# A change to a kernel

A Trainium2 kernel in Tile. Each change is traced through the code before it is run; then its result is given, and at the end why.

## The inputs

From the reference program:

~~~python
kernel_name = 'mk_hybrid_d2_jaxref_r8_632e92'
~~~

The reference program's inputs, by name, type and shape:

~~~text
L0_attn_a_X: float32 [2, 1024, 256]
L0_attn_a_Wq: float32 [256, 512]
L0_attn_a_Wk: float32 [256, 256]
L0_attn_a_Wv: float32 [256, 256]
L0_attn_a_Wo: float32 [512, 256]
L0_attn_b_Wq: float32 [256, 256]
L0_attn_b_Wk: float32 [256, 64]
L0_attn_b_Wv: float32 [256, 64]
L0_attn_b_Wproj: float32 [256, 256]
L0_ffn_W1: float32 [512, 256]
L0_ffn_b1: float32 [512]
L0_ffn_W2: float32 [512, 512]
L0_ffn_b2: float32 [512]
L0_ffn_W3: float32 [256, 512]
L0_ffn_b3: float32 [256]
L1_attn_a_Wq: float32 [256, 512]
L1_attn_a_Wk: float32 [256, 128]
L1_attn_a_Wv: float32 [256, 64]
L1_attn_a_Wo: float32 [256, 256]
L1_attn_a_lq1: float32 [16, 16]
L1_attn_a_lq2: float32 [16, 16]
L1_attn_a_lk1: float32 [16, 16]
L1_attn_a_lk2: float32 [16, 16]
L1_attn_a_rms_w: float32 [16]
L1_attn_b_Wq: float32 [256, 256]
L1_attn_b_Wk: float32 [256, 256]
L1_attn_b_Wv: float32 [256, 256]
L1_attn_b_Wo: float32 [256, 256]
L1_attn_b_Wbeta: float32 [256, 16]
L1_attn_b_ln_w: float32 [16, 16]
L1_attn_b_ln_b: float32 [16, 16]
L1_attn_b_Wg1: float32 [256, 16]
L1_attn_b_Wg2: float32 [16, 256]
L1_attn_b_norm_w: float32 [256]
L1_ffn_gate_W_packed: int32 [2048, 128]
L1_ffn_gate_scales: float32 [2048, 8]
L1_ffn_up_W_packed: int32 [2048, 128]
L1_ffn_up_scales: float32 [2048, 8]
L1_ffn_down_W_packed: int32 [256, 1024]
L1_ffn_down_scales: float32 [256, 64]
~~~

## The kernel

This version passes the check below. Parts that the changes do not touch are left out, as marked.

~~~python
import math
from contextlib import ExitStack
import numpy as np
import concourse.bass as bass
import concourse.tile as tile
from concourse import mybir
from concourse.masks import make_identity
F32 = mybir.dt.float32
I32 = mybir.dt.int32
BF16 = mybir.dt.bfloat16
AF = mybir.ActivationFunctionType
ALU = mybir.AluOpType
# ... lines 13 to 15 left out
B, T, C = 2, 1024, 256
NT = B * T
P = 128
NTT = NT // P
NB = T // P
# ... lines 21 to 30 left out
class Net:
    def __init__(self, ctx, tc, ins):
        self.tc, self.nc, self.ins = tc, tc.nc, ins
        self._flip = 0
        self.const = ctx.enter_context(tc.tile_pool(name="const", bufs=1))
# ... lines 36 to 42 left out
    def make_constants(self):
        nc, const = self.nc, self.const
        self.ident = const.tile([P, P], F32, name="ident")
        make_identity(nc, self.ident)
# ... lines 47 to 61 left out
        nc.vector.tensor_copy(self.ident_h, self.ident)
        nc.vector.tensor_copy(self.neg_h, self.neg)
        nc.vector.tensor_scalar(
            self.negT_h, self.tri, 1.0, -NEG, ALU.subtract, ALU.mult
# ... lines 66 to 77 left out
        at = 0
# ... lines 79 to 89 left out
    def load_rope(self, pool, name, d):
        t = pool.tile([P, 2, NB, d], F32, name=name)
        self.nc.scalar.dma_start(t, self.ins[name])
        return t[:, 0], t[:, 1]
    def copy(self, out, in_, scale=None):
        self._flip ^= 1
        if self._flip:
            if scale is None:
                self.nc.scalar.copy(out, in_)
            else:
                self.nc.scalar.activation(out, in_, AF.Copy, scale=scale)
        elif scale is None:
            self.nc.vector.tensor_copy(out, in_)
        else:
            self.nc.vector.tensor_scalar_mul(out, in_, scale)
    def layernorm_T(self, pool, work, psum, by_parity=False):
        nc = self.nc
        xT = pool.tile([P, 2, NT], F32, name="xnT")
        for b in range(B):
            st = work.tile([P, NB, 6], F32, tag="ln_st", name="ln_st")
            mv = work.tile([P, NB, 2], F32, tag="ln_mv", name="ln_mv")
            rstd = work.tile([P, NB], F32, tag="ln_rstd", name="ln_rstd")
            for i in range(NB):
                nc.vector.bn_stats(st[:, i, :], self.x[:, b * NB + i, :])
                nc.vector.bn_aggr(mv[:, i, :], st[:, i, :])
            nc.scalar.activation(rstd, mv[:, :, 1], AF.Sqrt, bias=self.eps[1e-5])
            nc.vector.reciprocal(rstd, rstd)
            for i in range(0, NB, 2):
                pt = psum.tile([P, 2, 2 * P], F32, tag="ln_t", name="ln_t")
                for j in range(2):
                    xn = work.tile([P, C], F32, tag="ln_xn", name="ln_xn")
                    nc.vector.tensor_scalar(
                        xn, self.x[:, b * NB + i + j, :], mv[:, i + j, 0:1],
                        rstd[:, i + j : i + j + 1], ALU.subtract, ALU.mult,
                    )
                    for kc in range(2):
                        src = xn[:, kc::2] if by_parity else xn[:, kc * P : (kc + 1) * P]
                        nc.tensor.transpose(pt[:, kc, j * P : (j + 1) * P], src, self.ident)
                t0 = (b * NB + i) * P
                self.copy(xT[:, :, t0 : t0 + 2 * P], pt)
        return xT
    def rsqrt(self, work, x, scale, add, tag):
        nc = self.nc
        y, z, w, n = (
            work.tile(list(x.shape), F32, tag=f"{tag}_{k}", name=f"rsq_{k}") for k in "yzwn"
        )
        k = (1024.0 / 27.0) ** 2
        nc.vector.tensor_scalar(n, x, k * scale, k * add, ALU.mult, ALU.add)
        nc.vector.tensor_scalar(
            y.bitcast(I32), n.bitcast(I32), -0.5, 1597463007.0, ALU.mult, ALU.add
        )
        nc.vector.tensor_tensor(z, y, y, ALU.mult)
        nc.vector.tensor_tensor(w, z, n, ALU.mult)
        nc.vector.scalar_tensor_tensor(z, w, -10.0 / 3.0, w, ALU.add, ALU.mult)
        nc.vector.scalar_tensor_tensor(y, z, 5.0, y, ALU.add, ALU.mult)
        nc.vector.tensor_tensor(z, y, y, ALU.mult)
# ... lines 146 to 164 stand in the diff
        nc = self.nc
        for b in range(B):
            for kc in range(2):
                src = xn[:, b, kc::2] if by_parity else xn[:, b, kc * P : (kc + 1) * P]
                nc.tensor.transpose(pt[:, kc, b * P : (b + 1) * P], src, self.ident)
        xT = work.tile([P, 2, B * P], F32, tag="xT", name="xT")
        nc.scalar.activation(xT, pt, AF.Copy, scale=-1.0)
        return xT
    def project(self, out, xT, tt, w, lo, hi):
        n = w.shape[1]
        for kc in range(n):
            self.nc.tensor.matmul(
                out, xT[:, kc, tt * P : (tt + 1) * P], w[:, kc, lo:hi],
                start=(kc == 0), stop=(kc == n - 1),
            )
    def add_projected(self, psum, work, y, i, tt, wo, bufs, bufs_t):
        nc = self.nc
        n = wo.shape[1]
        pt = psum.tile([P, 4, P], F32, tag="tp", name="yt_ps", bufs=bufs_t)
        for j in range(n):
            nc.tensor.transpose(pt[:, j, :], y[:, i, j * P : (j + 1) * P], self.ident)
        yT = work.tile([P, n, P], F32, tag="yT", name="yT")
        self.copy(yT, pt[:, 0:n, :])
        po = psum.tile([P, C], F32, tag="proj", name="po", bufs=bufs)
        for j in range(n):
            nc.tensor.matmul(po, yT[:, j, :], wo[:, j, :], start=(j == 0), stop=(j == n - 1))
        nc.vector.tensor_tensor(self.x[:, tt, :], self.x[:, tt, :], po, ALU.add)
    def rope(self, work, src, heads, d, cos, sin, halves, adds, tag):
        nc = self.nc
        t1 = work.tile([P, heads, d], F32, tag=f"{tag}1", name="rope1", bufs=1)
        t2 = work.tile([P, heads, d], F32, tag=f"{tag}2", name="rope2", bufs=1)
        s3 = src.rearrange("p (h d) -> p h d", d=d)
        nc.vector.tensor_tensor(
            t1, s3, cos.unsqueeze(1).to_broadcast([P, heads, d]), ALU.mult
        )
        for j in range(2):
            if halves:
                here = slice(j * d // 2, (j + 1) * d // 2)
                there = slice((1 - j) * d // 2, (2 - j) * d // 2)
            else:
                here, there = slice(j, d, 2), slice(1 - j, d, 2)
            nc.vector.tensor_tensor(
                t2[:, :, here], s3[:, :, there],
                sin[:, here].unsqueeze(1).to_broadcast([P, heads, d // 2]), ALU.mult,
# ... lines 209 to 211 left out
    def attn_a(self, w, wo, cos, sin):
        nc, tc = self.nc, self.tc
        with ExitStack() as ctx:
            big = ctx.enter_context(tc.tile_pool(name="a_big", bufs=1))
            work = ctx.enter_context(tc.tile_pool(name="a_work", bufs=2))
            with tc.tile_pool(name="a_ps_ln", bufs=2, space=PSUM) as ps:
                xT = self.layernorm_T(big, work, ps)
            ps = ctx.enter_context(tc.tile_pool(name="a_ps", bufs=1, space=PSUM))
# ... lines 220 to 224 left out
            for b in range(B):
                kT = big.tile([P, 2, T], F32, tag="kT", name="kT", bufs=2)
                v = big.tile([P, NB, 8, 32], F32, tag="v", name="v", bufs=2)
                for c in range(2):
                    inputs, next_rounds, next_outs = self.attn_a_chunk(pools, b, c, kT, v)
# ... lines 230 to 232 left out
    def attn_a_chunk(self, pools, b, c, kT, v):
        nc = self.nc
        ps, big, work, xT, w, wo, cos, sin, ones = pools
        NH, NKV, HD = 16, 8, 32
        qT = big.tile([P, 2, 2, 512], F32, tag="qT", name="qT", bufs=2)
        yT = big.tile([P, 4, 512], F32, tag="yT", name="yT", bufs=2)
        roped = {}
        def psum(name):
            return ps.tile([P, 2, 512], F32, tag="sc", name=name, bufs=3)
        def project(j):
            i = 4 * c + j
            pp = psum("pp")
            pq, pkv = pp[:, 0, :], pp[:, 1, :]
            self.project(pq, xT, b * NB + i, w, 0, 512)
            self.project(pkv, xT, b * NB + i, w, 512, 1024)
            qr = work.tile([P, 2, 2, 4, HD], F32, tag="qr", name="qr")
            kr = work.tile([P, NKV, HD], F32, tag="kr", name="kr")
            self.rope(work, pq, NH, HD, cos[:, i, :], sin[:, i, :], True,
                      [(qr[:, u].rearrange("p r s d -> p s r d"),
                        lambda t, u=u: t[:, 8 * u : 8 * u + 8, :].rearrange(
                            "p (s r) d -> p s r d", r=2)) for u in range(2)], "rq")
            self.rope(work, pkv[:, 0:256], NKV, HD, cos[:, i, :], sin[:, i, :], True,
                      [(kr, lambda t: t)], "rq")
            nc.scalar.copy(v[:, i], pkv[:, 256:512].rearrange("p (h d) -> p h d", d=HD))
            roped[j] = qr, kr
        def transpose(j):
            i = 4 * c + j
            qr, kr = roped[j]
            pt = psum("t_ps").rearrange("p a (n q) -> p (a n) q", q=P)
            for n in range(4):
                nc.tensor.transpose(pt[:, n, :], qr[:, n // 2, n % 2], self.ident)
            for u in range(2):
                nc.tensor.transpose(pt[:, 4 + u, :], kr[:, 4 * u : 4 * u + 4, :], self.ident)
            nc.scalar.copy(
                qT.rearrange("p u r t -> p (u r) t")[:, :, j * P : (j + 1) * P], pt[:, 0:4]
            )
            nc.vector.tensor_copy(kT[:, :, i * P : (i + 1) * P], pt[:, 4:6, :])
# ... lines 270 to 272 left out
        def scores(n):
            u, r, kb = order[n]
            q0 = max(512 * c, kb * P)
            m, off = 512 * (c + 1) - q0, q0 - 512 * c
            pr = work.tile([P, 4, 512], F32, tag="pr", name="pr", bufs=3)
            tiles = [psum("s") for _ in range(2)]
            for s in range(4):
                rows = slice(32 * s, 32 * s + 32)
                nc.tensor.matmul(
                    tiles[s // 2][:, s % 2, 0:m], kT[rows, u, kb * P : (kb + 1) * P],
                    qT[rows, u, r, off:512], start=True, stop=True,
                )
            for h in range(2):
                th = work.tile([P, 2, 512], F32, tag="th", name="th")
                nc.scalar.activation(
                    th[:, :, 0:m], tiles[h][:, :, 0:m], AF.Tanh, scale=1.0 / (16.0 * 50.0)
                )
                nc.scalar.activation(
                    pr[:, 2 * h : 2 * h + 2, off:512], th[:, :, 0:m], AF.Exp, scale=50.0
                )
                if kb >= 4 * c:
                    d = pr[:, 2 * h : 2 * h + 2, off : off + P]
                    nc.gpsimd.tensor_tensor(
                        d, d, self.tri.unsqueeze(1).to_broadcast([P, 2, P]), ALU.mult
                    )
            probs[n] = pr, off
        def weigh(n):
            u, r, kb = order[n]
            pr, off = probs.pop(n)
            if kb == 0:
                acc[0] = [ps.tile([P, 512], F32, tag=t, name=t) for t in ("py", "sm")]
            py, sm = acc[0]
            for out, s_of in ((py, True), (sm, False)):
# ... lines 306 to 311 left out
            if kb == end:
                turned = [work.tile([P, 16, 32], F32, tag=f"tn{k}", name="turned", bufs=1) for k in "ys"]
                for t, a in zip(turned, (py, sm)):
# ... lines 315 to 323 left out
        def both(n):
            if n < len(order):
                scores(n)
            if n > 0:
                weigh(n - 1)
        def output(j):
            po = psum("po")[:, 0, 0:C]
# ... lines 331 to 334 left out
            xs = self.x[:, b * NB + 4 * c + j, :]
# ... lines 336 to 343 left out
        return (
            inputs, [step(both, n) for n in range(len(order) + 1)],
            [step(output, j) for j in range(4)],
        )
    def ffn0(self, w1, w2, w3, b1, b2, b3):
        nc, tc = self.nc, self.tc
        with ExitStack() as ctx:
            big = ctx.enter_context(tc.tile_pool(name="f_big", bufs=1))
            work = ctx.enter_context(tc.tile_pool(name="f_work", bufs=2))
            ps = ctx.enter_context(tc.tile_pool(name="f_ps", bufs=2, space=PSUM))
            xT = self.layernorm_T(big, work, ps)
            for c in range(4):
                cols = slice(c * 512, (c + 1) * 512)
                h1 = work.tile([P, 4, 512], F32, tag="h1", name="h1")
                h2 = work.tile([P, 4, 512], F32, tag="h2", name="h2")
                for src, at, n, w, bias, dst in (
                    (xT, cols, 2, w1, b1, h1), (h1, slice(0, 512), 4, w2, b2, h2),
# ... lines 361 to 380 left out
    def attn_b(self, w, wo, cos, sin):
        nc, tc = self.nc, self.tc
        with ExitStack() as ctx:
            big = ctx.enter_context(tc.tile_pool(name="b_big", bufs=1))
            work = ctx.enter_context(tc.tile_pool(name="b_work", bufs=2))
            with tc.tile_pool(name="b_ps_ln", bufs=2, space=PSUM) as ps:
                xT = self.layernorm_T(big, work, ps)
            ps = ctx.enter_context(tc.tile_pool(name="b_ps", bufs=1, space=PSUM))
# ... lines 389 to 397 left out
            for b in range(B):
                kT = big.tile([P, T], F32, tag="kT", name="kT", bufs=2)
                v = big.tile([P, NB, 4, 32], F32, tag="v", name="v", bufs=2)
                nc.gpsimd.memset(v[:, :, :, 16:32], 1.0)
                for c in range(2):
                    first, next_second, next_outs = self.attn_b_chunk(
                        pools, b, c, kT, v, qpad[c]
# ... lines 405 to 408 left out
    def attn_b_chunk(self, pools, b, c, kT, v, qk):
        nc = self.nc
        ps, big, work, xT, w, wo, cos, sin, kpad = pools
        HD = 16
        qT = big.tile([P, 4, 512], F32, tag="qT", name="qT")
        qmT = big.tile([P, 4, 512], F32, tag="qmT", name="qmT", bufs=2)
        yT = big.tile([P, 2, 512], F32, tag="yT", name="yT", bufs=2)
        nm2 = work.tile([P, 4, 4, 4], F32, tag="nm2", name="nm2")
        def psum(name):
            return ps.tile([P, 512], F32, tag="sc", name=name, bufs=6)
        def project(j):
            i = 4 * c + j
            pp = psum("pp")
            self.project(pp[:, 0:384], xT, b * NB + i, w, 0, 384)
# ... lines 423 to 425 left out
            self.rope(
# ... lines 427 to 431 left out
                ], "rq",
# ... lines 433 to 436 left out
        def transposed(j, dst):
            pt = psum("qt_ps").rearrange("p (t q) -> p t q", q=P)
            for t in range(4):
                nc.tensor.transpose(pt[:, t, :], qk[:, j, t], self.ident)
            self.copy(dst[:, :, j * P : (j + 1) * P], pt)
        def transpose(j):
            i = 4 * c + j
            pt = psum("kt_ps")[:, 0:P]
            nc.tensor.transpose(pt, kpad[i % 2], self.ident)
            nc.scalar.copy(kT[:, i * P : (i + 1) * P], pt)
            transposed(j, qT)
        def highest(j, t, lo):
            i = 4 * c + j
            n = min(512, (i + 1) * P - lo)
            diag = lo + n == (i + 1) * P
            tiles = [psum("s1") for _ in range(4)]
            for g in range(4):
                rows = slice(32 * g, 32 * g + 32)
                nc.tensor.matmul(
                    tiles[g][:, 0:n], qT[rows, t, j * P : (j + 1) * P], kT[rows, lo : lo + n],
                    start=True, stop=not diag,
                )
            for g in range(4):
                if diag:
                    nc.tensor.matmul(
                        tiles[g][:, n - P : n], self.ident_h, self.neg_h, start=False, stop=True
                    )
                out = qk[:, j, t, g, HD : HD + 1] if lo == 0 else nm2[:, j, t, g : g + 1]
                nc.vector.tensor_reduce(out, tiles[g][:, 0:n], AX.X, ALU.max, negate=True)
        def maxima(j):
            if c == 1:
                m = qk[:, j, :, :, HD]
                nc.vector.tensor_tensor(m, m, nm2[:, j], ALU.min)
# ... lines 470 to 473 left out
        def scores(n):
            t, kb = order[n]
            q0 = max(512 * c, kb * P)
            m, off = 512 * (c + 1) - q0, q0 - 512 * c
            pr = work.tile([P, 4, 512], F32, tag="pr", name="pr", bufs=3)
            tiles = [psum("s2") for _ in range(4)]
            diag = kb >= 4 * c
            for g in range(4):
                rows = slice(32 * g, 32 * g + 32)
                nc.tensor.matmul(
                    tiles[g][:, 0:m], kT[rows, kb * P : (kb + 1) * P], qmT[rows, t, off:512],
                    start=True, stop=not diag,
                )
            for g in range(4):
                if diag:
                    nc.tensor.matmul(
                        tiles[g][:, 0:P], self.ident_h, self.negT_h, start=False, stop=True
                    )
                nc.scalar.activation(pr[:, g, off:512], tiles[g][:, 0:m], AF.Exp, scale=0.25)
            probs[n] = pr, off
# ... lines 494 to 497 left out
                acc[0] = ps.tile([P, 512], F32, tag="py", name="py", bufs=2)
# ... lines 499 to 506 left out
        def both(n):
            if n < len(order):
                scores(n)
            if n > 0:
                weigh(n - 1)
        def output(j):
            po = psum("po")[:, 0:C]
# ... lines 514 to 517 left out
            xs = self.x[:, b * NB + 4 * c + j, :]
# ... lines 519 to 522 left out
        for j in range(4):
# ... lines 524 to 526 left out
            quads = [
                step(highest, j, t, lo)
                for lo in range(0, (4 * c + j + 1) * P, 512) for t in range(4)
# ... lines 530 to 535 left out
        return (
            first, [step(both, n) for n in range(len(order) + 1)],
# ... lines 538 to 547 left out
        at = 16 * (t % 2)
# ... lines 549 to 556 left out
    def diff_lambda(self, ins):
        nc = self.nc
        nl = self.const.tile([P, 16], F32, name="neg_lam")
        with self.tc.tile_pool(name="lam", bufs=1) as pool:
# ... lines 561 to 570 left out
            nc.vector.tensor_tensor(nl, e[:, 1, :], e[:, 0, :], ALU.subtract)
            nc.vector.tensor_scalar_add(nl, nl, -(0.8 - 0.6 * math.exp(0.0)))
        return nl
    def attn_d_ffn1(self, w, wo, cos, sin, nlam, rms_w, deq):
        nc, tc = self.nc, self.tc
        NH, NKV, D = 16, 4, 16
        with ExitStack() as ctx:
            big = ctx.enter_context(tc.tile_pool(name="d_big", bufs=1))
            work = ctx.enter_context(tc.tile_pool(name="d_work", bufs=2))
            ps = ctx.enter_context(tc.tile_pool(name="d_ps", bufs=1, space=PSUM))
            nc.vector.tensor_scalar(
                wo, wo, rms_w, 1.0 - (0.8 - 0.6 * math.exp(0.0)), ALU.mult, ALU.mult
            )
            in_g = big.tile([P, 4], F32, name="in_g")
            nc.gpsimd.memset(in_g, 1.0)
            for pattern, base, cm in (([[-32, 4]], 0, 1), ([[32, 4]], 15, -1)):
                nc.gpsimd.affine_select(
                    out=in_g, in_=in_g, compare_op=ALU.is_ge, fill=0.0, base=base,
                    pattern=pattern, channel_multiplier=cm,
                )
            half = big.tile([P, 2], F32, name="half")
            nc.vector.tensor_reduce(half[:, 0:1], in_g, AX.X, ALU.add)
            nc.vector.tensor_scalar(half[:, 1:2], half[:, 0:1], -1.0, 1.0, ALU.mult, ALU.add)
            mask = big.tile([P, T], BF16, name="mask")
            nc.gpsimd.memset(mask[:, 0 : T - P], 0.0)
            nc.gpsimd.tensor_copy(mask[:, T - P : T], self.neg)
            ctx.enter_context(tc.manual_schedule(engines={mybir.EngineType.PE}))
            kT = [big.tile([P, 2, T], F32, name=f"kT{b}") for b in range(B)]
            v = [big.tile([P, NB, NKV, 32], F32, name=f"v{b}") for b in range(B)]
            for b in range(B):
                nc.gpsimd.memset(v[b][:, :, :, D:32], 1.0)
            pools = (ps, work, w, cos, sin, half, nlam, mask)
            at, pairs = {}, []
            def add(n, *steps):
                at.setdefault(max(n, -1), []).extend(steps)
            for i in range(NB):
                n = 16 * i
                tile_ = type("tile", (), {})()
                blocks = [
                    self.attn_d_block(pools, tile_, b, i, kT[b], v[b]) for b in range(B)
                ]
                for m, step in zip(
                    (-15, -13, -11, -8, -5, -2),
                    (*self.attn_d_inputs(ps, work, tile_, i), *blocks[0][0], *blocks[1][0]),
                ):
                    add(n + m if i else -1, step)
                for _, units in blocks:
                    pairs.extend(units)
                n += 16
                normalize, project = self.attn_d_out(ps, work, tile_, wo, i)
                rows, turn, gate, gelu, up, down = self.ffn1_parts(ps, work, i, deq)
                add(n + 2, normalize)
                add(n + 4, project, rows)
                add(n + 6, turn)
                for k in range(4):
                    add(n + 7 + k, gate[2 * k], gate[2 * k + 1])
                    add(n + 12 + k, up[2 * k], up[2 * k + 1])
                add(n + 10, gelu)
                for k, step in zip((16, 17, 18, 19, 19, 20, 20, 21), down):
                    add(n + k, step)
            for n in range(-1, max(at) + 1):
                fill = at.get(n, [])
                if n < 0:
                    steps = fill
                else:
                    scores, _, _, _ = pairs[n] if n < len(pairs) else ([], None, [], [])
                    values = pairs[n - 3][3] if 0 <= n - 3 < len(pairs) else []
                    turns = pairs[n - 2][2] if 0 <= n - 2 < len(pairs) else []
                    differ = [pairs[n - 1][1]] if 0 <= n - 1 < len(pairs) else []
                    k = (len(fill) + 1) // 2
                    steps = (
                        scores[:1] + values + differ + fill[:k] + turns[:1] + scores[1:]
                        + turns[1:] + fill[k:]
                    )
                for step in steps:
# ... lines 646 to 652 stand in the diff
        return rows, turn
    def attn_d_block(self, pools, tile_, b, qb, kT, v):
        nc = self.nc
        ps, work, w, cos, sin, half, nlam, neg_row = pools
        NH, NKV, D = 16, 4, 16
        nk = (qb + 1) * P
        here = slice(qb * P, nk)
        both = qb < 4
        made, shared = {}, {}
        def psum(name):
            return ps.tile([P, 2, 512], F32, tag="sc", name=name, bufs=3)
        def project():
            pp = psum("pp")
# ... lines 666 to 692 stand in the diff
            own = {}
            def begin():
                bufs = (6, 4)
                if both:
                    p = [
                        work.tile([P, 2, 512], F32, tag=f"p{a}", name="p", bufs=bufs[a])
                        for a in range(2)
                    ]
                    own["p"] = [[p[a][:, h, 0:nk] for a in range(2)] for h in range(2)]
                else:
                    own["p"] = [
                        [
                            work.tile([P, T], F32, tag=f"p{a}", name="p", bufs=bufs[a])[:, 0:nk]
# ... lines 706 to 720 stand in the diff
                nc.scalar.activation(
                    own["p"][h][a], e, AF.Exp, bias=own["nm"][:, h, a : a + 1], scale=sign,
                    accum_out=own["sm"][:, h, a : a + 1],
# ... lines 724 to 733 stand in the diff
                    nc.vector.tensor_reduce(
                        own["nm"][:, h], tiles[h][:, :, 0:nk], AX.X, ALU.max, negate=True
                    )
# ... lines 737 to 757 stand in the diff
                nc.vector.reciprocal(rs, sm)
                nc.vector.tensor_tensor(ra, sm[:, :, 0], rs[:, :, 1], ALU.mult)
                for h in range(2):
                    head = 4 * (s + h) + t
                    p1 = own["p"][h][1]
                    nc.gpsimd.tensor_scalar(
                        p1, p1, ra[:, h : h + 1], nlam[:, head : head + 1], ALU.mult, ALU.mult
                    )
                    diag = p1[:, here]
                    nc.gpsimd.affine_select(
                        out=diag, in_=diag, compare_op=ALU.is_ge, fill=NEG, base=0,
                        pattern=[[-1, P]], channel_multiplier=1,
                    )
            def difference():
                md = own["md"]
                for h in range(2):
                    p0, p1 = own["p"][h]
                    nc.vector.tensor_tensor_reduce(
# ... lines 776 to 797 stand in the diff
            if t == 0:
                shared["py"] = ps.tile([P, 4, P], F32, tag="py", name="py")
            py = shared["py"]
            for kb in range(qb + 1):
                for g in range(4):
                    nc.tensor.matmul(
                        py[32 * g : 32 * g + 32, t, :], v[:, kb, g, :], shared[t, g][:, kb, :],
                        start=(kb == 0), stop=(kb == qb),
                    )
            if t == 3:
                if b == 0:
                    tile_.turned = work.tile(
                        [P, B, 4, 4, 32], F32, tag="turned", name="turned", bufs=1
                    )
                nc.vector.transpose(
                    tile_.turned[:, b].rearrange("p t n d -> p (t n d)"),
                    py.rearrange("p t q -> p (t q)"),
                )
        units = [pair(t, s) for t in range(4) for s in (0, 2)]
        for t in range(4):
            units[2 * t + 1][3].append(lambda t=t: weigh(t))
        return [project, transpose], units
    def attn_d_out(self, ps, work, tile_, wo, i):
        nc = self.nc
        def normalize():
            turned = tile_.turned
            flat = turned.rearrange("p b t n d -> p (b t n) d")
            sq = work.tile([P, 32, 16], F32, tag="pair", name="sq", bufs=1)
# ... lines 826 to 841 left out
            tile_.yT = work.tile([P, 4, P], F32, tag="yT", name="yT", bufs=1)
            nc.vector.transpose(
                tile_.yT.rearrange("p i q -> p (i q)"), pair.rearrange("p i n d -> p (i n d)")
            )
        def project():
            po = ps.tile([P, 2, 512], F32, tag="sc", name="po", bufs=3)[:, :, 0:C]
            for b in range(B):
                for u in range(2):
                    nc.tensor.matmul(
                        po[:, b], tile_.yT[:, 2 * b + u, :], wo[:, u, :],
                        start=(u == 0), stop=(u == 1),
                    )
                xs = self.x[:, b * NB + i, :]
                nc.vector.tensor_tensor(xs, xs, po[:, b], ALU.subtract)
        return normalize, project
    def dequantize(self, pool, name, packed, scales):
# ... lines 858 to 860 left out
        with tc.tile_pool(name=f"{name}_dq", bufs=2, side="right") as work:
            for lo in range(0, 2048, N):
                pk = work.tile([P, N], I32, tag="pk", name="pk")
                sc = work.tile([P, N], F32, tag="sc", name="sc")
                nc.sync.dma_start(pk, packed[:, lo : lo + N])
                for j in range(8):
                    nc.sync.dma_start(
                        sc[16 * j : 16 * j + 16, :],
                        scales[j, lo : lo + N].partition_broadcast(16),
                    )
                m = work.tile([P, 2, N], I32, tag="m", name="m")
                sg = work.tile([P, 2, N], I32, tag="sg", name="sg")
                for dst, mask in ((m, 7), (sg, 8)):
                    nc.vector.tensor_single_scalar(dst[:, 0, :], pk, mask, ALU.bitwise_and)
                    nc.vector.tensor_scalar(
                        dst[:, 1, :], pk, 4, mask, ALU.logical_shift_right, ALU.bitwise_and
                    )
                a = work.tile([P, 2, N], F32, tag="a", name="a")
                c = work.tile([P, 2, N], F32, tag="c", name="c")
                sign = work.tile([P, 2, N], F32, tag="sign", name="sign")
                nc.vector.tensor_scalar(a, m, 4.0, 0.0, ALU.subtract, ALU.max)
                nc.scalar.activation(c, m, AF.Relu, bias=self.minus12, scale=2.0)
                nc.scalar.activation(sign, sg, AF.Copy, bias=1.0, scale=-0.25)
                nc.gpsimd.tensor_tensor(a, a, c, ALU.add)
                nc.vector.tensor_tensor(a, a, m, ALU.add)
                nc.gpsimd.tensor_tensor(a, a, sign, ALU.mult)
                nc.vector.scalar_tensor_tensor(
                    out[:, :, lo : lo + N], a, 0.5,
                    sc.unsqueeze(1).to_broadcast([P, 2, N]), ALU.mult, ALU.mult,
                )
        return out
    def ffn1_parts(self, ps, work, i, deq):
        nc = self.nc
# ... lines 894 to 900 stand in the diff
            f.inter = work.tile([P, 16, B * P], F32, tag="inter", name="inter", bufs=1)
        def hidden(m2, w):
            ph = ps.tile([P, 2, 256], F32, tag="g", name="ph")
            for j in range(2):
                m = 2 * m2 + j
                for kc in range(2):
                    nc.tensor.matmul(
                        ph[:, j, :], w[:, kc, m * P : (m + 1) * P], f.xT[:, kc, :],
                        start=(kc == 0), stop=(kc == 1),
                    )
            out = f.inter[:, 2 * m2 : 2 * m2 + 2, :]
            if w is wg:
                nc.scalar.copy(out, ph)
            else:
                nc.vector.tensor_tensor(out, out, ph, ALU.mult)
        def gelu():
            nc.scalar.activation(f.inter, f.inter, AF.Gelu_apprx_tanh)
        def down(b, quarter):
            if b == quarter == 0:
                f.po = ps.tile([P, B, C], F32, tag="g", name="po")
            for m in range(4 * quarter, 4 * quarter + 4):
                nc.tensor.matmul(
                    f.po[:, b], f.inter[:, m, b * P : (b + 1) * P],
                    wd[:, m % 2, (m // 2) * C : (m // 2 + 1) * C],
                    start=(m == 0), stop=(m == 15),
                )
            if quarter == 3:
                xs = self.x[:, b * NB + i, :]
                nc.vector.tensor_tensor(xs, xs, f.po[:, b], ALU.add)
        return (
            rows, turn, [lambda m=m: hidden(m, wg) for m in range(8)], gelu,
# ... lines 932 to 934 left out
    def ttt_ffn1(self, w, deq):
        nc, tc = self.nc, self.tc
        D = 16
        with ExitStack() as ctx:
            big = ctx.enter_context(tc.tile_pool(name="t_big", bufs=1))
            work = ctx.enter_context(tc.tile_pool(name="t_work", bufs=2))
            ps = ctx.enter_context(tc.tile_pool(name="t_ps", bufs=1, space=PSUM))
# ... lines 942 to 946 left out
            nc.vector.tensor_reduce(
                t.pos, self.ident.rearrange("p (h c) -> p c h", c=16), AX.X, ALU.add
# ... lines 949 to 954 left out
            nc.vector.tensor_tensor(later, t.causal[:, 0:1], t.pos[:, 0:1], ALU.subtract)
            nc.vector.tensor_scalar(t.causal, t.causal, later, None, ALU.subtract)
            t.half = big.tile([P, 2], F32, name="half")
            nc.vector.tensor_reduce(
                t.half, self.ident.rearrange("p (h j c) -> p j h c", j=2, c=16), AX.XY, ALU.add
# ... lines 960 to 994 left out
            for i in range(NB):
                next_data, inputs = None, [lambda: None] * 9
                if i + 1 < NB:
# ... lines 998 to 1009 left out
                for n in range(8):
# ... lines 1011 to 1027 left out
                    if n == 7:
                        qh = work.tile([P, 8, 4, D], F32, tag="qh", name="qh")
                        nc.scalar.copy(qh, pq)
                        if i + 1 < NB:
# ... lines 1032 to 1039 left out
    def ttt_product(self, out, lhs, rhs, first, start_all=False):
        for g in range(4):
            for r in range(4):
                p = slice(32 * r, 32 * r + 32)
# ... lines 1044 to 1047 left out
    def ttt_inputs(self, i):
        nc, t = self.nc, self.t
        big, work, ps, dram = t.pools
        w = t.w
        D = 16
# ... lines 1053 to 1055 left out
        def begin():
            t_.xn = self.layernorm_rows(work, i)
        def turn():
            pt = gen("ln_t").rearrange("p (k t) -> p k t", k=2)
            t_.xT = self.layernorm_turn(work, pt, t_.xn, False)
        def to_diagonal(kind, src, scale):
            pt = gen("kq_t").rearrange("p (g n c) -> p n g c", g=4, c=D)
            for b in range(B):
                by_f = work.tile([P, 2, 8, D], F32, tag="by_f", name="by_f")
                nc.scalar.activation(
                    by_f.rearrange("p f h d -> p h f d"), src(b), AF.Copy, scale=scale
                )
                for f in range(2):
                    nc.tensor.transpose(
                        pt[:, :, 2 * b + f, :], by_f[:, f].rearrange("p h d -> p (h d)"),
                        self.ident,
                    )
            for j in range(2):
                nc.scalar.activation(
                    t_.kqT[:, :, kind, :, j, :], pt, AF.Copy, scale=t.half[:, j : j + 1]
                )
        def keys():
# ... lines 1078 to 1080 left out
            for b in range(B):
                pqk = gen("pqk")
                self.project(pqk, t_.xT, b, w["wqkv"], 0, 512)
                nc.scalar.activation(q[:, b], pqk[:, 0:C], AF.Tanh, scale=0.5)
# ... lines 1085 to 1151 left out
        def weights(pairs):
            ag, kq = t_.ag, t_.kq
            for pair in pairs:
# ... lines 1155 to 1162 left out
                at = slice(2 * pair, 2 * pair + 2)
# ... lines 1164 to 1172 left out
        def low_ranks():
            t_.low = []
            for name, m in (("th", w["wbeta"]), ("g1T", w["wg1"])):
# ... lines 1176 to 1182 left out
                if name == "th":
                    nc.scalar.activation(a, pe[0:16, 0:C], AF.Tanh, scale=0.5)
# ... lines 1185 to 1187 left out
        def rates():
# ... lines 1189 to 1196 left out
            own = work.tile([P, 2, B, 8, 16], F32, tag="own", name="own", bufs=1)
            nc.vector.tensor_tensor(
                own.rearrange("p f b n c -> p (f b n) c"),
# ... lines 1200 to 1202 left out
            nc.vector.tensor_reduce(
                eta.rearrange("p n (b f) -> p f b n", f=2), own, AX.X, ALU.add
# ... lines 1205 to 1213 left out
            nc.scalar.activation(sg.rearrange("p b c -> p (b c)"), pg, AF.Tanh, scale=0.5)
# ... lines 1215 to 1218 left out
    def ttt_step(self, n, data, last):
        nc, t = self.nc, self.t
        work, ps = t.pools[1:3]
        D = 16
        def tile_(name, shape=(P, 4, D), bufs=2):
# ... lines 1224 to 1233 left out
        sq, sm = tile_("k_sq"), tile_("var", (P, 4))
        nc.scalar.activation(sq, kh, AF.Square)
        nc.vector.tensor_reduce(sm, sq, AX.X, ALU.add)
        rstd = self.rsqrt(work, sm, 1.0 / D, 1e-6, "kr")
        hat, rate = tile_("hat"), tile_("rate", (P, 4))
        nc.vector.tensor_tensor(hat, kh, by_g(rstd), ALU.mult)
        gp = tile_("gp", (P, 2, 4, D))
# ... lines 1241 to 1244 left out
        m = tile_("m", (P, 2, 4))
# ... lines 1246 to 1250 left out
        vs = tile_("vs", bufs=3)
        nc.vector.tensor_tensor(vs, gw, by_g(rate), ALU.mult)
        return vs
    def ttt_outputs(self, i, data, qh):
        nc, t = self.nc, self.t
        big, work, ps, dram = t.pools
        D = 16
        o = work.tile([P, B, C], F32, tag="o", name="o")
        def heads(x):
            return x.rearrange("p b (h e) -> p (b h) e", e=D)
        def normalize():
# ... lines 1262 to 1272 left out
            for step in range(2):
                r = work.tile([P, 32], F32, tag="o_r", name="o_r")
                nc.scalar.activation(sq, o, AF.Square)
                nc.vector.tensor_reduce(r, heads(sq), AX.X, ALU.add)
                r = self.rsqrt(work, r, 1.0 / D, (1e-6, 4e-6)[step], "rk")
                nc.vector.tensor_tensor(
                    heads(o), heads(o), r.unsqueeze(2).to_broadcast([P, 32, D]), ALU.mult
# ... lines 1280 to 1286 left out
        def turn():
            pt = ps.tile([P, 2, B * P], F32, tag="gen", name="o_t", bufs=2)
            for b in range(B):
                for kc in range(2):
                    nc.tensor.transpose(
                        pt[:, kc, b * P : (b + 1) * P], o[:, b, kc * P : (kc + 1) * P], self.ident
                    )
            data.oT = work.tile([P, 2, B * P], F32, tag="xT", name="oT")
            nc.scalar.copy(data.oT, pt)
        def project():
            po = ps.tile([P, B, C], F32, tag="gen", name="po", bufs=2)
            for b in range(B):
                self.project(po[:, b], data.oT, b, t.w["wo"], 0, C)
                xs = self.x[:, b * NB + i, :]
                nc.vector.tensor_tensor(xs, xs, po[:, b], ALU.add)
        return [normalize, turn, project]
    def ffn1_tile(self, i, deq):
        nc, t = self.nc, self.t
        big, work, ps, dram = t.pools
# ... lines 1306 to 1308 left out
        def rows():
            f.xn = self.layernorm_rows(work, i)
        def turn():
            pt = ps.tile([P, 2, B * P], F32, tag="gen", name="ln_t", bufs=2)
            f.xT = self.layernorm_turn(work, pt, f.xn, True)
# ... lines 1314 to 1327 left out
        def down(b, half):
# ... lines 1329 to 1336 left out
            if half == 1:
                xs = self.x[:, b * NB + i, :]
                nc.vector.tensor_tensor(xs, xs, f.po[:, b], ALU.add)
        return [rows, turn] + [lambda m=m: hidden(m) for m in range(8)] + [
# ... lines 1341 to 1343 left out
def build(tc, ins, out, first=0, last=6):
    nc = tc.nc
    with ExitStack() as ctx:
# ... lines 1347 to 1358 left out
        with tc.tile_pool(name="w0", bufs=1) as w0:
# ... lines 1360 to 1365 left out
            w1, w2, w3 = (net.load_w(w0, f"w{i}", [ins[f"{p}W{i}T"]]) for i in (1, 2, 3))
# ... lines 1367 to 1409 left out
def _rope_tables(d, halves):
    f = np.float32
    inv = f(1.0) / np.power(f(10000.0), np.arange(0, d, 2, dtype=f) / f(d))
    ang = (np.arange(T, dtype=f)[:, None] * inv[None, :]).astype(np.float64)
# ... lines 1414 to 1416 left out
    else:
        c, s = np.stack([cos, cos], 2).reshape(T, d), np.stack([-sin, sin], 2).reshape(T, d)
    both = np.stack([c, s]).astype(f).reshape(2, NB, P, d)
    return np.ascontiguousarray(both.transpose(2, 0, 1, 3))
def arrange(inputs):
# ... lines 1422 to 1429 left out
    for i in (1, 2, 3):
        out[f"L0_ffn_W{i}T"] = a[f"L0_ffn_W{i}"].T
    for i in (1, 2):
        out[f"L0_ffn_b{i}"] = a[f"L0_ffn_b{i}"].reshape(4, P).T
# ... lines 1434 to 1445 left out
    out["L1_attn_b_norm_w"] = out["L1_attn_b_norm_w"].reshape(2, P).T
    for k in ("gate", "up"):
        for part in ("W_packed", "scales"):
            t = a[f"L1_ffn_{k}_{part}"].T
            t = t.reshape(-1, 8, P, 2).transpose(0, 1, 3, 2).reshape(-1, 2048)
            out[f"L1_ffn_{k}_{part.replace('W_', '')}"] = t
    t = a["L1_ffn_down_W_packed"].T.reshape(8, P, C).transpose(1, 0, 2)
    out["L1_ffn_down_packed"] = t.reshape(P, 2048)
    t = a["L1_ffn_down_scales"].T.reshape(8, 8, C).transpose(1, 0, 2)
# ... lines 1455 to 1459 left out
def program(arrays, first=0, last=6):
# ... lines 1461 to 1466 left out
    out = nc.dram_tensor("out", (B, T, C), F32, kind="ExternalOutput").ap()
# ... lines 1468 to 1476 left out
~~~

## The check

Each version is built for the chip and then run in the instruction-level simulator with its race detector on. The run must end, and the outputs must be finite and agree with the reference within bounds. A version can fail by a data race, a semaphore race, a deadlock, NaN or inf, wrong values, a read of memory that it has not written, or a refusal by the build. The simulator fills memory that was never written with NaN and refuses most reads of bytes that still belong to an earlier tile. Tile gives a tile its slot at its first write; tiles of one tag take their slots in the order in which the code first writes them, while other ready work may be reordered; a deadlock over slots is found when the kernel is built.

## Change 1, to the kernel above

~~~diff
--- before.py
+++ after.py
@@ -146,19 +146,21 @@
         nc.vector.tensor_tensor(w, z, n, ALU.mult)
         nc.vector.scalar_tensor_tensor(y, w, -64.0 / 3.0, y, ALU.add, ALU.mult)
         return y
-    def layernorm_rows(self, work, i):
+    def layernorm_rows(self, work, i, bufs=2):
         nc = self.nc
         st = work.tile([P, B, 6], F32, tag="ln_st", name="ln_st")
         mv = work.tile([P, B, 2], F32, tag="ln_mv", name="ln_mv")
         for b in range(B):
             nc.vector.bn_stats(st[:, b, :], self.x[:, b * NB + i, :])
             nc.vector.bn_aggr(mv[:, b, :], st[:, b, :])
+        mean = mv[:, :, 0]
+        nc.gpsimd.tensor_scalar(mean, mean, -1.0, 1.0, ALU.mult, ALU.mult)
         rstd = self.rsqrt(work, mv[:, :, 1], 1.0, 1e-5, "ln")
-        xn = work.tile([P, B, C], F32, tag="ln_xn", name="ln_xn")
+        xn = work.tile([P, B, C], F32, tag="ln_xn", name="ln_xn", bufs=bufs)
         for b in range(B):
             nc.gpsimd.tensor_scalar(
                 xn[:, b], self.x[:, b * NB + i, :], mv[:, b, 0:1], rstd[:, b : b + 1],
-                ALU.subtract, ALU.mult,
+                ALU.add, ALU.mult,
             )
         return xn
     def layernorm_turn(self, work, pt, xn, by_parity):
@@ -646,7 +648,7 @@
                     step()
     def attn_d_inputs(self, ps, work, tile_, i):
         def rows():
-            tile_.xn = self.layernorm_rows(work, i)
+            tile_.xn = self.layernorm_rows(work, i, 1)
         def turn():
             pt = ps.tile([P, 2, 512], F32, tag="sc", name="ln_t", bufs=3)[:, :, 0:256]
             tile_.xT = self.layernorm_turn(work, pt, tile_.xn, False)
@@ -666,27 +668,32 @@
             pq, pkv = pp[:, 0, :], pp[:, 1, :]
             self.project(pq, tile_.xT, b, w, 0, 512)
             self.project(pkv[:, 0:192], tile_.xT, b, w, 512, 704)
-            qr = work.tile([P, 4, NKV, 32], F32, tag="qr", name="qr", bufs=1)
-            kr = work.tile([P, NKV, 32], F32, tag="kr", name="kr", bufs=1)
+            qr = work.tile([P, 4, NKV + 2, 32], F32, tag="qr", name="qr", bufs=1)
+            kr = work.tile([P, NKV + 2, 32], F32, tag="kr", name="kr", bufs=1)
             self.rope(
                 work, pq, NH, 32, cos[:, qb, :], sin[:, qb, :], False,
-                [(qr, lambda t: t.rearrange("p (g t) d -> p t g d", t=4))], "rq",
+                [(qr[:, :, 0:NKV], lambda t: t.rearrange("p (g t) d -> p t g d", t=4))], "rq",
             )
             self.rope(work, pkv[:, 0:128], NKV, 32, cos[:, qb, :], sin[:, qb, :], False,
-                      [(kr, lambda t: t)], "rq")
+                      [(kr[:, 0:NKV], lambda t: t)], "rq")
+            nc.gpsimd.tensor_scalar(
+                qr[:, :, NKV:], qr[:, :, 0:2], 1.0, 1.0, ALU.mult, ALU.mult
+            )
+            nc.gpsimd.tensor_scalar(kr[:, NKV:], kr[:, 0:2], 1.0, 1.0, ALU.mult, ALU.mult)
             nc.scalar.copy(
                 v[:, qb, :, 0:D], pkv[:, 128:192].rearrange("p (g d) -> p g d", d=D)
             )
             made["r"] = qr, kr
         def transpose():
             qr, kr = made["r"]
-            pt = psum("t_ps").rearrange("p a (n q) -> p (a n) q", q=P)
-            for t in range(4):
-                nc.tensor.transpose(pt[:, t, :], qr[:, t], self.ident)
-            nc.tensor.transpose(pt[:, 4, :], kr, self.ident)
-            qT = work.tile([P, 4, P], F32, tag="qT", name="qT")
-            nc.scalar.activation(qT, pt[:, 0:4, :], AF.Copy, scale=0.25)
+            qT = work.tile([P, 2, 4, P], F32, tag="qT", name="qT")
             for a in range(2):
+                pt = psum("t_ps").rearrange("p a (n q) -> p (a n) q", q=P)
+                heads = slice(2 * a, 2 * a + 4)
+                for t in range(4):
+                    nc.tensor.transpose(pt[:, t, :], qr[:, t, heads], self.ident)
+                nc.tensor.transpose(pt[:, 4, :], kr[:, heads], self.ident)
+                nc.scalar.activation(qT[:, a], pt[:, 0:4, :], AF.Copy, scale=0.25)
                 nc.vector.tensor_scalar_mul(kT[:, a, here], pt[:, 4, :], half[:, a : a + 1])
             made["q"] = qT
         def pair(t, s):
@@ -706,15 +713,20 @@
                             for a in range(2)
                         ] for _ in range(2)
                     ]
-                for k in ("nm", "sm", "rs"):
+                for k in ("nm", "nm2", "sm", "rs"):
                     own[k] = work.tile([P, 2, 2], F32, tag=k, name=k, bufs=4)
                 for k in ("ra", "md"):
                     own[k] = work.tile([P, 2], F32, tag=k, name=k, bufs=4)
-            def score(out, h, a, lo, hi):
-                rows = slice(32 * (s + h), 32 * (s + h) + 32)
-                nc.tensor.matmul(
-                    out, made["q"][rows, t, :], kT[rows, a, lo:hi], start=True, stop=not both
-                )
+            def scores(lo, hi):
+                tiles = [psum("e") for _ in range(2)]
+                for a in range(2):
+                    for h in range(2):
+                        r = 32 * ((s + h + 2 * a) % 4)
+                        nc.tensor.matmul(
+                            tiles[h][:, a, 0 : hi - lo], made["q"][r : r + 32, a, t, :],
+                            kT[r : r + 32, a, lo:hi], start=True, stop=not both,
+                        )
+                return tiles
             def mask(out):
                 nc.tensor.matmul(out, self.ident_h, self.neg_h, start=False, stop=True)
             def exponential(h, a, e, sign):
@@ -724,10 +736,7 @@
                 )
             def scores_small():
                 begin()
-                tiles = [psum("e") for _ in range(2)]
-                for a in range(2):
-                    for h in range(2):
-                        score(tiles[h][:, a, 0:nk], h, a, 0, nk)
+                tiles = scores(0, nk)
                 for h in range(2):
                     for a in range(2):
                         mask(tiles[h][:, a, here])
@@ -737,21 +746,23 @@
                     for a in range(2):
                         exponential(h, a, tiles[h][:, a, 0:nk], 1.0)
                 scale()
-            def scores_large(a):
-                if a == 0:
+            def scores_large(lo, hi):
+                if lo == 0:
                     begin()
-                tiles = [psum("e").rearrange("p a k -> p (a k)") for _ in range(2)]
-                for lo, hi in ((0, 512), (512, nk)):
-                    for h in range(2):
-                        score(tiles[h][:, lo:hi], h, a, lo, hi)
+                tiles = scores(lo, hi)
+                nm = own["nm"] if lo == 0 else own["nm2"]
                 for h in range(2):
-                    p = own["p"][h][a]
-                    nc.vector.tensor_tensor_reduce(
-                        p, tiles[h][:, 0:nk], neg_row[:, T - nk : T], -1.0, 3e38,
-                        ALU.add, ALU.min, own["nm"][:, h, a : a + 1],
-                    )
-                    exponential(h, a, p, -1.0)
-                if a == 1:
+                    for a in range(2):
+                        nc.vector.tensor_tensor_reduce(
+                            own["p"][h][a][:, lo:hi], tiles[h][:, a, 0 : hi - lo],
+                            neg_row[:, T - nk + lo : T - nk + hi], -1.0, 3e38,
+                            ALU.add, ALU.min, nm[:, h, a : a + 1],
+                        )
+                if hi == nk:
+                    nc.vector.tensor_tensor(own["nm"], own["nm"], nm, ALU.min)
+                    for a in range(2):
+                        for h in range(2):
+                            exponential(h, a, own["p"][h][a], -1.0)
                     scale()
             def scale():
                 sm, rs, ra = (own[k] for k in ("sm", "rs", "ra"))
@@ -776,22 +787,22 @@
                         p0, p0, p1, own["rs"][:, h, 0:1], -3e38, ALU.add, ALU.max,
                         md[:, h : h + 1],
                     )
+                nc.gpsimd.tensor_scalar(md, md, -1.0, 1.0, ALU.mult, ALU.mult)
                 for h in range(2):
                     p0 = own["p"][h][0]
-                    nc.gpsimd.tensor_scalar(
-                        p0, p0, md[:, h : h + 1], 1.0, ALU.subtract, ALU.mult
-                    )
+                    nc.gpsimd.tensor_scalar(p0, p0, md[:, h : h + 1], 1.0, ALU.add, ALU.mult)
             def turn(h):
                 dT = psum("dT").rearrange("p a (n q) -> p (a n) q", q=P)
                 for kb in range(qb + 1):
                     nc.tensor.transpose(
                         dT[:, kb, :], own["p"][h][0][:, kb * P : (kb + 1) * P], self.ident
                     )
-                pT = work.tile([P, NB, P], F32, tag="pT", name="pT", bufs=5)
+                pT = work.tile([P, NB, P], F32, tag="pT", name="pT", bufs=4)
                 nc.scalar.activation(pT[:, 0 : qb + 1, :], dT[:, 0 : qb + 1, :], AF.Exp)
                 shared[t, s + h] = pT
             return (
-                [scores_small] if both else [lambda: scores_large(0), lambda: scores_large(1)],
+                [scores_small] if both else
+                [lambda: scores_large(0, 512), lambda: scores_large(512, nk)],
                 difference, [lambda: turn(0), lambda: turn(1)], [],
             )
         def weigh(t):
@@ -894,7 +905,7 @@
         wg, wu, wd = deq
         f = type("ffn", (), {})()
         def rows():
-            f.xn = self.layernorm_rows(work, i)
+            f.xn = self.layernorm_rows(work, i, 1)
         def turn():
             pt = ps.tile([P, 2, 512], F32, tag="sc", name="ln_t", bufs=3)[:, :, 0:256]
             f.xT = self.layernorm_turn(work, pt, f.xn, True)
~~~

### Trace

**Step 1. Hunks in order.**
- `layernorm_rows`: takes `bufs`, negates `mv[:, :, 0]` in place on GpSimd, gives `ln_xn` a buffer count, and changes subtract to add.
- `attn_d_inputs` and the `ffn1_parts` `rows`: `ln_xn` with one buffer.
- `project`: `qr` becomes [P,4,6,32] and `kr` [P,6,32], with two GpSimd copies of heads 0:2 into 4:6.
- `transpose`: `qT` becomes [P,2,4,P]. Two `psum("t_ps")` tiles of tag `sc` replace one.
- `begin`: adds tag `nm2`. `scores(lo, hi)` uses rotated row groups.
- `scores_small` and `scores_large(lo, hi)`: split by key range instead of by `a`, with the minima merged.
- `difference`: negates `md` and adds it. `pT` goes from 5 buffers to 4.

**Step 2. Layernorm.** Does the sign stay right? `mean` becomes -mean, and (x + (-mean))·rstd equals the old value. The variance column `mv[:, :, 1]` is untouched. The operands are SBUF tiles, which GpSimd may access. The negation and its later reads are dependencies on the one tile `mv`, which the framework tracks.

**Step 3. One buffer for `ln_xn`.** Can two rows be live at once? Input rows for i+1 run at 16i+1 and their turn at 16i+3. FFN rows for tile i run at 16i+20 and their turn at 16i+22. Modulo 16 the order is 1, 3, 4, 6, so each turn precedes the next rows. For i=0 the input steps all sit at -1 in order. No overlap arises.

**Step 4. Rotated heads.** `heads = slice(2 * a, 2 * a + 4)` gives heads 0,1,2,3 for a=0 and 2,3,0,1 for a=1, since slots 4 and 5 hold copies of 0 and 1. Scores use `r = 32 * ((s + h + 2 * a) % 4)`. With s=2, h=1, a=1, r = 32·(5%4) = 32, and block 1 of the second turn holds head 3 = s+h. With s=0, h=0, a=1, r=64, and block 2 holds head 0. The mask `half` depends on p mod 32 only, so rotation by 64 keeps it. Slots 4 and 5 are written before the transposes read them.

**Step 5. Banks in `scores`.** The four matmuls go to `tiles[h][:, a, ...]`, each a separate 512-fp32 bank, so no two row groups write one bank within the call. This respects the Trainium skill's PSUM page, which says two row tiles may not write one bank at a time. On the large path the widths are 512 and nk-512, which is 128 to 512.

**Step 6. Large path values.** For nk=640 the first mask slice is columns 384:896, all zeros. The second is 896:1024, the diagonal. Each half yields a minimum of negated scores; `nm` and `nm2` are merged by `ALU.min` before any exponential. `nm2` is written only by the large path and is never read by the small path.

**Step 7. Probability slots.** `p1` has four buffers. Pair n writes two while pair n-1 holds two; pair n-2 was differenced at step n-1. `p0` has six: n, n-1 and n-2; pair n-3 was turned at step n-1. Writing `p1` earlier in the step still fits.

**Step 8. `pT` with four.** `weigh(t)` needs four. It is issued through `values` at step n for pair n-3, ahead of `turns` for pair n-2. The next `pT` therefore waits only on earlier TensorE work. This is tight, but acyclic.

**Step 9. Space.** `qT` adds 4096 B over two buffers, `qr` 1024, `kr` 256 and `nm2` 128 when padded to 32 B each. `ln_xn` returns 2048 and `pT` 4096. The net is -640 B. PSUM stays at 3·2 + 1 + 1 = 8 banks.

**Step 10. `qT` lifetimes against the schedule.** The offsets `(-15, -13, -11, -8, -5, -2)` pair the last entry with block b=1's `transpose`. For tile i+1 it runs at 16(i+1)-2 = 16i+14. Block b=1 of tile i supplies pairs 16i+8 to 16i+15, so its `made["q"]` is read until step 16i+15. Block b=0 of tile i+1 was transposed at 16i+8 and is also live. `qT` takes the default `bufs=2` of `d_work`. Thus at 16i+14 both `qT` slots are occupied, and the third tile's first write must wait for the scores of step 16i+15.

Before the change, what was held meanwhile? One `t_ps` tile of `sc`, waiting for the ScalarE copy into `qT`. Two of three `sc` slots stayed free, exactly what the two `e` tiles need.

**Step 11. The same place after the change.** Take i=0, step 14. By `k = (len(fill) + 1) // 2`, the transpose goes in either the first or the second part of fill; both precede step 15. The loop over `a` makes two `t_ps` tiles:
- a=0: TensorE fills the first; `nc.scalar.activation(qT[:, a], pt[:, 0:4, :], ...)` is the first write of the new `qT` and cannot get a slot.
- a=1: TensorE fills the second; its activation writes the same `qT` tile and waits too.

Neither `sc` slot can be released, because each `pt` has an unexecuted ScalarE reader. One `sc` slot remains of `bufs=3`.

Step 15 begins with `scores_small` of pair 15, calling `tiles = [psum("e") for _ in range(2)]`. The (a=0, h=0) matmul takes the last slot. The (a=0, h=1) matmul needs a second slot. The first `e` tile cannot be drained either: its a=1 matmul follows in the loop, and its reduction reads both halves.

**Step 12. Can order relieve it?** `tc.manual_schedule(engines={mybir.EngineType.PE})` fixes TensorE's order, so the step-14 transposes precede the step-15 scores. The cycle closes: the `e` slot waits for `t_ps` release, that waits for the `qT` copy, that waits for a `qT` slot, that waits for the old `qT`'s last score, and that waits for the `e` slot. If step 14 placed the transpose before a `turns` step, the single free slot would serve that `dT`, but step 15 would still need two. The implementation of manual scheduling is not printed; the name and the hand-laid step list indicate program order.

**Step 13. `difference`.** `md` is negated after both reductions and then added to p0: the same values. Both are SBUF operands on GpSimd.

**Step 14. Weighing.** Values, banks, space and the other slots close. The one fault is the slot cycle over `sc` and `qT` at steps 14 and 15. It does not depend on timing once TensorE is in program order, and would be met when the kernel is built. The forecast is a deadlock.

Verdict before the run: it deadlocks (chance of passing: 10 in 100).

### Result

The version deadlocked.

~~~text
DeadlockException: Deadlock detected!
Tile qT_9697 (needed by I-9704, InstActivation from kernel.py::696) is waiting for a slot of tag 'qT' (without tag= or offset=, a tile's tag is its name) of pool 'd_work' (bufs=2); all of that tag's slots are held by qT_8885, qT_9361.
Tile e_9731 (needed by I-9733, InstMatmult from kernel.py::725) is waiting for a slot of tag 'sc' of pool 'd_ps' (bufs=3); all of that tag's slots are held by e_9730, t_ps_9698, t_ps_9706.
If the tiles on a line above must be live at the same time, raise bufs= for their tag or give some of them another tag.
  line 1485, in kernel: nc = program(arrays)
  line 1479, in program: with tile.TileContext(nc) as tc:
~~~

## Trying a fix

Steps 10 to 12 found it. `qT_9697`, written by the activation I-9704, meets both slots held by `qT_8885` and `qT_9361`. `t_ps_9698` and `t_ps_9706` wait behind it, `e_9730` has the third `sc` slot, and `e_9731` gets none. The second transpose must follow step 15.

~~~diff
--- before.py
+++ after.py
@@ -613,5 +613,5 @@
                 ]
                 for m, step in zip(
-                    (-15, -13, -11, -8, -5, -2),
+                    (-15, -13, -11, -8, -5, 0),
                     (*self.attn_d_inputs(ps, work, tile_, i), *blocks[0][0], *blocks[1][0]),
                 ):
~~~

The b=1 transpose now stands at step 16(i+1), after the last score of the previous b=1 `qT`, and eight steps before its own first use. Step -8 for b=0 already follows that block's last score. `qr` and `kr` with one buffer are next written at residue 5, and no space is added. The fill of step 16 shares `sc` with draining score tiles. The remaining risk is a second fault in the new score path that the deadlock hid. Chance of passing: 83 in 100.

The patched version passed the check.

The patched version passed the simulator check but was not run on a chip. The pass shows that the slot cycle is gone and that the check found no second fault behind it. The patch cures the fault for the check. The b=1 `transpose` now stands eight steps ahead of its block's first score instead of ten, and every part of the change is kept. A third `qT` buffer would cost 4096 B, more than SBUF has left in this kernel, and no run tried it.

## Why change 1 failed

The deciding rule comes from the message: a tile waits until a slot of its tag is free. When the tile that waits is the output of a PSUM tile's reader, the PSUM slot waits with it.

The passing kernel had the same schedule and the same wait for `qT`. It made only one `t_ps` there, so two `sc` slots were left for the scores that free the old `qT`.

On a chip. The build stops while the instructions are being ordered, so no program exists and nothing reaches a chip.

The trace in hindsight. Steps 10 and 11 decided it: the third `qT` at step 14, then "One `sc` slot remains of `bufs=3`" against two `e` tiles. The message shows exactly those holders.

Recounted and correct: the -640 B sum in step 9, the 8 PSUM banks, the modulo-16 order 1, 3, 4, 6 in step 3, and the mask slices 384:896 and 896:1024 in step 6.

Step 12 rested on `manual_schedule`, whose code is not printed; the result agrees with its reading. The message does not say which tile index `i` was being ordered, so i=0 in step 11 is likely only. The trace named no second fault, and the patched version's pass agrees with that.

To carry over. When a step in a hand-laid schedule starts to hold more slots of a tag than it held, check whether the output tile of their reader can get its own slot at that step, and count the slots left for the work that would free it.
